# Adaptive layer-norm transformer block with banded attention and top-two expert routing

A Trainium2 kernel in Tile, and a series of changes to it. Each change is traced through the code, then its result is given.

The kernel walks 64 `steps`, written here as (b,u) for 16 batches of 4 query blocks, and calls `between` at places 0 to 3 of each to interleave attention with projection, finishing and expert work. The first 14 batches form five groups: route computes row positions r.pos, scatter writes scaled rows to a DRAM table by indirect DMAs from GpSimd, and quads of 128-row tiles pass beat_a, beat_b and beat_c. combined then gathers each row's two expert results and adds them into `out`. Scatter and combined share the two entries that `window` holds at place 0 of a step or in a `tick` of the closing loop, scatter being served first; the last two batches run through every expert in that loop. Tile slots and Tile's semaphores order all of it, inside `tc.manual_schedule()`.

## The inputs

The reference program's inputs, by name, type and shape:

~~~text
L0_attn_x: float32 [16, 512, 128]
L0_attn_wq: float32 [128, 128]
L0_attn_bq: float32 [128]
L0_attn_wk: float32 [128, 128]
L0_attn_bk: float32 [128]
L0_attn_wv: float32 [128, 128]
L0_attn_bv: float32 [128]
L0_attn_wo: float32 [128, 128]
L0_attn_bo: float32 [128]
L0_ffn_gate_w: float32 [8, 128]
L0_ffn_w1: float32 [8, 128, 128]
L0_ffn_w2: float32 [8, 128, 128]
L0_ffn_w3: float32 [8, 128, 128]
L0_ffn_w1s: float32 [1, 128, 128]
L0_ffn_w2s: float32 [1, 128, 128]
L0_ffn_w3s: float32 [1, 128, 128]
L0_c: float32 [16, 128]
L0_wmod: float32 [128, 768]
~~~

## The kernel

This version passes the check below. Parts that the changes do not touch are left out, as marked.

~~~python
import math
from contextlib import ExitStack
import numpy as np
import concourse.bass as bass
import concourse.tile as tile
from concourse import mybir
from concourse._compat import with_exitstack
F32 = mybir.dt.float32
BF16 = mybir.dt.bfloat16
I32 = mybir.dt.int32
AF = mybir.ActivationFunctionType
ALU = mybir.AluOpType
AX = mybir.AxisListType
PSUM = bass.MemoryType.PSUM
DRAM = bass.MemoryType.DRAM
P = 128
B, S, D = 16, 512, 128
H, DH, WINDOW = 16, 8, 32
E = 8
NT = S // P
QB = 64
NB = S // QB
QM = 32
KM = QM + 2 * WINDOW
U = 128
NU = S // U
G, J = 4, 4
SP = S + 2 * WINDOW
EPS = 1e-5
SCALE = DH ** -0.5
NEG = -1e30
GROUPS = (3, 3, 3, 3, 2)
SORTED = sum(GROUPS)
MAX_T = 4 * max(GROUPS)
QUAD = 4
def quads_of(nb):
    return -(-(2 * nb * NT + E - 1) // QUAD)
MAX_R = QUAD * quads_of(max(GROUPS))
@with_exitstack
def adaln_block(ctx: ExitStack, tc: tile.TileContext, x, wq, bq, wk, bk, wv, bv, wo, bo,
                gate_w, w1, w2, w3, w1s, w2s, w3s, c, wmod, k_wide, k_onehot, out):
    nc = tc.nc
    const = ctx.enter_context(tc.tile_pool(name="const", bufs=1))
    dram = ctx.enter_context(tc.tile_pool(name="dram", bufs=1, space=DRAM))
    x_p = ctx.enter_context(tc.tile_pool(name="x", bufs=6))
    wk_p = ctx.enter_context(tc.tile_pool(name="wk", bufs=3))
    def mm(o, lhsT, rhs, start=True, stop=True):
        nc.tensor.matmul(o, lhsT, rhs, start=start, stop=stop)
    small = const.tile([27, D], F32, name="small")
    nc.scalar.dma_start(out=small[0:16, :], in_=c)
    setup = ctx.enter_context(tc.tile_pool(name="setup", bufs=1))
    wmod_sb = wk_p.tile([P, QUAD, 3 * D], F32, tag="wg", name="wmod_sb", bufs=3).rearrange("p k c -> p (k c)")[:, 0 : 6 * D]
    nc.scalar.dma_start(out=wmod_sb, in_=wmod)
    n_first = 140
    wide_1 = const.tile([P, n_first], F32, name="wide_1")
# ... lines 56 to 60 left out
    def load_x(b):
        if b < B:
            xs[b] = x_p.tile([P, NT, D], F32, tag="x", name=f"x{b}")
            nc.sync.dma_start(out=xs[b], in_=x[b].rearrange("(t p) d -> p t d", p=P))
    load_x(0)
    w_in_all = wk_p.tile([P, QUAD, D], F32, tag="xg", name="w_in", bufs=3)
# ... lines 67 to 77 left out
    packed = const.tile([P, k_onehot.shape[1]], BF16, name="packed")
# ... lines 79 to 95 left out
    wide_2 = const.tile([P, k_wide.shape[1] - n_first], F32, name="wide_2")
# ... lines 97 to 102 left out
    bo_rows = setup.tile([B, D], F32, name="bo_rows")
    nc.sync.dma_start(out=bo_rows, in_=bo.unsqueeze(0).to_broadcast([B, D]))
    ws_sb = const.tile([P, 3, D], F32, name="ws_sb")
    w1s_sb, w3s_sb, w2s_sb = (ws_sb[:, n, :] for n in range(3))
    experts = dram.tile([E, P, 3 * D], F32, name="experts")
    apart = const.tile([1, 1], F32, name="apart")
    zero = const.tile([P, D], F32, name="zero")
    neg_half = const.tile([P, NT], F32, name="neg_half")
    NPC = 5
    pieces_of = [const.tile([P, 4, G, 32], BF16, name=f"pieces{n}") for n in range(NPC)]
    NVO = 3
    v_own_of = [const.tile([P, 2, 4 * 8 * 32 + 16], F32, name=f"v_own{n}") for n in range(NVO)]
    smallT = const.tile([P, 27], F32, name="smallT")
    modT = const.tile([P, 6, B], F32, name="modT")
    wT = [const.tile([P, D], F32, name=f"wT{n}") for n in range(4)]
# ... lines 118 to 120 left out
    mod_rows = dram.tile([B, 5, D], F32, name="mod_rows")
    def mod(m, b):
        return modT[:, m, b : b + 1]
    def rows_of(b, m0, m1, t):
        nc.sync.dma_start(
            out=t, in_=mod_rows[b : b + 1, m0:m1, :].rearrange("b m d -> b (m d)").to_broadcast([P, (m1 - m0) * D])
        )
    first_of = [sum(GROUPS[:g]) for g in range(len(GROUPS))] + list(range(SORTED, B))
    group_of = [g for g, nb in enumerate((*GROUPS, *[1] * (B - SORTED))) for _ in range(nb)]
    scores = [const.tile([P, nb * NT, E], F32, name=f"scores{g}") for g, nb in enumerate(GROUPS)]
    scores += [const.tile([P, NT, E], F32, name=f"scores_all{b}") for b in range(SORTED, B)]
    table = [dram.tile([MAX_R * P, D], F32, name=f"table{n}") for n in range(2)]
    result = [dram.tile([quads_of(nb) * QUAD * P, D], F32, name=f"result{g}") for g, nb in enumerate(GROUPS)]
    with ExitStack() as c1:
        act = c1.enter_context(tc.tile_pool(name="act", bufs=2))
        tiny = c1.enter_context(tc.tile_pool(name="tiny", bufs=4))
        ps_s = c1.enter_context(tc.tile_pool(name="ps_s", bufs=3, space=PSUM))
        ps_m = c1.enter_context(tc.tile_pool(name="ps_m", bufs=2, space=PSUM))
        def misc(name):
            return ps_m.tile([P, 512], F32, tag="m", name=name)
        def moments(b, name):
            stats = tiny.tile([P, NT, 6], F32, tag="stats", name=f"stats_{name}")
            mv = tiny.tile([P, NT, 2], F32, tag="mv", name=f"mv_{name}")
# ... lines 144 to 147 left out
            veps = tiny.tile([P, NT], F32, tag="veps", name=f"veps_{name}")
            rstd = tiny.tile([P, NT], F32, tag="rstd", name=f"rstd_{name}")
            shift = tiny.tile([P, NT], F32, tag="shift", name=f"shift_{name}")
# ... lines 151 to 155 left out
        def normalized(b, name, rstd, shift):
            xn = wk_p.tile([P, NT, D], F32, tag="xn", name=f"xn_{name}", bufs=1)
            for t in range(NT):
                nc.scalar.activation(
                    xn[:, t, :], xs[b][:, t, :], AF.Identity, bias=shift[:, t : t + 1], scale=rstd[:, t : t + 1]
                )
            return xn
        def transposed_to(ps, src):
            for t in range(NT):
                nc.tensor.transpose(ps[:, t * P : (t + 1) * P], src[:, t, :], ident)
        def padded(tag, b):
            t = act.tile([P, SP], F32, tag=tag, name=f"{tag}_{b}")
            nc.gpsimd.memset(t[:, 0:WINDOW], 0.0)
            nc.gpsimd.memset(t[:, SP - WINDOW : SP], 0.0)
            return t
        def turned_once(n, w):
            ps = misc(f"w_{n}")
            nc.tensor.transpose(ps[:, 0:D], w, ident)
            nc.vector.tensor_copy(wT[n], ps[:, 0:D])
        def modulated(m0, m1):
            ps = misc(f"mod_{m0}")
            for m in range(m0, m1):
                mm(ps[:, (m - m0) * B : (m - m0 + 1) * B], wmod_sb[:, m * D : (m + 1) * D], smallT[:, 0:B])
            nc.vector.tensor_copy(modT[:, m0:m1, :].rearrange("p m b -> p (m b)"), ps[:, 0 : (m1 - m0) * B])
        def before_first():
            half = setup.tile([B, D], F32, name="half")
# ... lines 182 to 192 left out
        def zero_but_ones(t):
            nc.gpsimd.memset(t, 0.0)
            nc.gpsimd.memset(
                t[:, :, 0 : 4 * 8 * 32].rearrange("p s (m c) -> p s m c", c=32)[:, :, :, DH : DH + 1], 1.0
            )
        def operands():
            for t in v_own_of[:2]:
                zero_but_ones(t)
            for t in pieces_of[:2]:
                nc.gpsimd.tensor_copy(t.rearrange("p i g r -> p (i g r)"), pieces_0)
        def more_operands():
            for t in pieces_of[2:]:
                nc.gpsimd.tensor_copy(t.rearrange("p i g r -> p (i g r)"), pieces_0)
            zero_but_ones(v_own_of[2])
            nc.gpsimd.memset(zero, 0.0)
        def gate(t, shape, name):
            mag = setup.tile(shape, F32, name=f"mag_{name}")
            nc.vector.scalar_tensor_tensor(mag, t, -1.0, t, ALU.mult, ALU.max)
            nc.vector.tensor_scalar_max(mag, mag, 0.25)
            sign = setup.tile(shape, F32, name=f"sign_{name}")
            nc.vector.tensor_scalar(sign, t, 0.0, 2.0, ALU.is_ge, ALU.mult)
            nc.vector.scalar_tensor_tensor(t, sign, -1.0, mag, ALU.add, ALU.mult)
        def before_second():
# ... lines 216 to 219 left out
            rows = wk_p.tile([P, QUAD, 3 * D], F32, tag="wg", name="setup_rows", bufs=3).rearrange("p k c -> p (k c)")[0:B, 0 : 5 * D]
# ... lines 221 to 227 left out
            wo_pairs = wk_p.tile([P, QUAD, D], F32, tag="xg", name="wo_pairs", bufs=3)[:, 0, :]
# ... lines 229 to 233 left out
            bv_c = setup.tile([P, B], F32, name="bv_c")
# ... lines 235 to 243 left out
        def experts_and_zeros():
            for n, w in enumerate((w1, w3, w2)):
                nc.sync.dma_start(out=experts[:, :, n * D : (n + 1) * D], in_=w)
                yield
            for t in table:
                for n in range(0, MAX_R, 8):
                    nc.sync.dma_start(
                        out=t.rearrange("(r p) d -> p r d", p=P)[:, n : n + 8, :],
                        in_=zero.unsqueeze(1).to_broadcast([P, 8, D]),
                    )
                    yield
        class Batch:
            pass
        def project(b):
# ... lines 258 to 269 left out
            qT = wk_p.tile([P, S], F32, tag="qT", name=f"qT_{b}", bufs=1)
            nc.scalar.activation(qT, ps, AF.Identity, bias=bq_c)
            m.q_own = act.tile([P, S // QM, J, QM], F32, tag="q_own", name=f"q_own_{b}")
            def separate(j):
                scaled = nc.vector.tensor_scalar_mul if b == 0 and j % 2 else nc.scalar.mul
                scaled(m.q_own[:, :, j, :], qT.rearrange("p (i q) -> p i q", q=QM), head_of_row[:, j : j + 1])
# ... lines 276 to 301 left out
        def edge(u):
            return 0 if u == 0 else 2 if u == NU - 1 else 1
        spare = []
        def score_banks(name):
            t = [ps_s.tile([P, 2, 512], F32, tag="s", name=f"{name}_{n}") for n in range(2)]
            return t, [t[g // 2][:, g % 2, :] for g in range(G)]
        def row_max(b, u, kT, q_own):
            neg = tiny.tile([P, 4, G], F32, tag="neg", name=f"neg_{b}_{u}")
# ... lines 310 to 333 left out
        def shifts(b, u, pieces):
            ps = misc(f"neg_{b}_{u}")
            for i in range(4):
                mm(ps[:, i * P : (i + 1) * P], pieces[:, i].rearrange("p g r -> p (g r)"), ident_bf)
            sh = wk_p.tile([P, 512], BF16, tag="sh", name=f"sh_{b}_{u}")
            nc.scalar.copy(sh, ps)
            return sh
        def weights(b, u, kT, q_own, sh):
# ... lines 342 to 356 left out
            w = wk_p.tile([P, G, 512], F32, tag="w", name=f"w_{b}_{u}", bufs=2)
            def exp(n):
                nc.scalar.activation(w[:, 2 * n : 2 * n + 2, :], tiles[n], AF.Exp, scale=SCALE)
            exp(0)
            return w, lambda: exp(1)
        def average(b, u, w, v_own):
            t = spare.pop() if spare else ps_s.tile([P, 2, 512], F32, tag="s", name=f"o_{b}_{u}")
            spare.clear()
            w = w.rearrange("p g (a h j q) -> p g a h j q", a=2, h=2, j=J)
            for a in range(2):
                c = slice(4 * KM + a * QB, 4 * KM + (a + 1) * QB)
                v, m0 = v_own[2 * u + a]
                for s in range(2):
                    for n in range(2):
                        for g in range(G):
                            k0 = s * 4 * 8 * 32 + (m0 + 2 * g + n) * 32
                            mm(t[32 * g : 32 * g + 32, n, c], v[:, k0 : k0 + 32], w[:, g, a, :, 2 * n + s, :],
                               start=s == 0, stop=s == 1)
            raw = wk_p.tile([P, 2, U], F32, tag="raw", name=f"raw_{b}_{u}", bufs=2)
            nc.scalar.copy(raw, t[:, :, 4 * KM : 4 * KM + U])
            return raw
        def divide(b, u, raw, o):
            ps = misc(f"raw_{b}_{u}")
            for n in range(2):
                nc.tensor.transpose(ps[:, n * P : (n + 1) * P], raw[:, n, :], ident)
            both = ps[:, 0 : 2 * P].rearrange("p (k c) -> p k c", c=16)
            rec = tiny.tile([P, H], F32, tag="rec", name=f"rec_{b}_{u}", bufs=2)
            nc.vector.reciprocal(rec, both[:, :, DH])
            nc.vector.tensor_tensor(
                o[:, u, :].rearrange("p (k c) -> p k c", c=DH), both[:, :, 0:DH],
                rec.unsqueeze(2).to_broadcast([P, H, DH]), ALU.mult,
            )
        def load_rows(b):
            m = made[b]
            m.rows = wk_p.tile([P, 5, D], F32, tag="mb", name=f"mb_{b}", bufs=2)
            rows_of(b, 0, 5, m.rows.rearrange("p m d -> p (m d)"))
        def prepare(b):
            m = made[b]
            m.woT = wk_p.tile([P, D], F32, tag="wog", name=f"wog_{b}", bufs=2)
            nc.gpsimd.tensor_tensor(m.woT, woT, m.rows[:, 0, :], ALU.mult)
            nc.gpsimd.tensor_tensor(xs[b], xs[b], m.rows[:, 1, :].unsqueeze(1).to_broadcast([P, NT, D]), ALU.add)
        def finish(b):
# ... lines 399 to 402 left out
            oT = wk_p.tile([P, S], F32, tag="oT", name=f"oT_{b}", bufs=1)
# ... lines 404 to 414 left out
            h2 = h2_of[b] = wk_p.tile([P, NT, D], F32, tag="h2", name=f"h2_{b}", bufs=4)
# ... lines 416 to 420 left out
            h2T = h2T_of[b] = wk_p.tile([P, S], F32, tag="h2T", name=f"h2T_{b}", bufs=2)
# ... lines 422 to 440 left out
            y = wk_p.tile([P, S], F32, tag="y", name=f"ysg_{b}", bufs=2)
# ... lines 442 to 449 left out
        def gated(name, both, w_silu, w_mul):
            t = ps_s.tile([P, 2, 512], F32, tag="s", name=f"uv_{name}")
            both(t[:, 0, :], w_silu)
            both(t[:, 1, :], w_mul)
            a = wk_p.tile([P, 512], F32, tag="g", name=f"g_{name}", bufs=2)
            nc.scalar.activation(a, t[:, 0, :], AF.Tanh, scale=0.5)
            nc.vector.scalar_tensor_tensor(a, a, 1.0, t[:, 0, :], ALU.add, ALU.mult)
            h = wk_p.tile([P, 512], F32, tag="h", name=f"h_{name}", bufs=2)
            nc.vector.scalar_tensor_tensor(h, a, 0.5, t[:, 1, :], ALU.mult, ALU.mult)
            return h
        def choices(new, sc, n, top, one):
            def bc(t):
                return t.unsqueeze(2).to_broadcast([P, n, E])
            def best(p, k):
                m = top[:, k, :]
                nc.vector.tensor_reduce(m, p, AX.X, ALU.max)
                eq = new("r_eq", ["n", E])
                nc.vector.tensor_tensor(eq, p, bc(m), ALU.is_equal)
                nc.vector.tensor_tensor(eq, eq, rank.unsqueeze(1).to_broadcast([P, n, E]), ALU.mult)
                first = new("r_first", ["n"])
                nc.vector.tensor_reduce(first, eq, AX.X, ALU.max)
                one.append(new(f"r_one{k}", ["n", E]))
                nc.vector.tensor_tensor(one[k], eq, bc(first), ALU.is_equal)
            m = new("r_m", ["n"])
            nc.vector.tensor_reduce(m, sc, AX.X, ALU.max)
            nc.vector.tensor_tensor(sc, sc, bc(m), ALU.subtract)
            yield
            nc.scalar.activation(sc, sc, AF.Exp)
            yield
            tot = new("r_tot", ["n"])
            nc.vector.tensor_reduce(tot, sc, AX.X, ALU.add)
            nc.vector.reciprocal(tot, tot)
            nc.vector.tensor_tensor(sc, sc, bc(tot), ALU.mult)
            best(sc, 0)
            yield
            rest = new("r_rest", ["n", E])
            nc.vector.scalar_tensor_tensor(rest, one[0], -2.0, sc, ALU.mult, ALU.add)
            best(rest, 1)
        def maker(n, nr, g):
            def new(tag, shape, dtype=F32, bufs=1):
                most = math.prod({"n": MAX_T, "r": MAX_R}.get(k, k) for k in shape)
                shape = [{"n": n, "r": nr}.get(k, k) for k in shape]
                t = tiny.tile([P, most], dtype, tag=tag, name=f"{tag}_{g}", bufs=bufs)[:, 0 : math.prod(shape)]
                if len(shape) == 1:
                    return t
                names = "abc"[: len(shape)]
                return t.rearrange(
                    f"p ({' '.join(names)}) -> p {' '.join(names)}", **{x: k for x, k in zip(names[1:], shape[1:])}
                )
            return new
        scores_T = {}
        def scores_of(b):
            sc = scores[group_of[b]]
            new = maker(NT, 1, group_of[b])
            one = []
            yield from choices(new, sc, NT, new("r_top", [2, "n"], bufs=3), one)
            nc.vector.tensor_tensor(one[0], one[0], one[1], ALU.add)
            nc.vector.tensor_tensor(sc, sc, one[0], ALU.mult)
            p = tiny.tile([P, NT, 3, E], BF16, tag="r_pieces", name=f"r_pieces_{b}", bufs=2)
            for k in range(3):
                nc.vector.tensor_copy(p[:, :, k, :], sc)
                if k < 2:
                    nc.vector.tensor_tensor(sc, sc, p[:, :, k, :], ALU.subtract)
            yield
            ps = misc(f"scT_{b}")
            for t in range(NT):
                mm(ps[0 : 3 * E, t * P : (t + 1) * P], p[:, t].rearrange("p k e -> p (k e)"), ident_bf)
            sT = tiny.tile([3 * E, S], BF16, tag="scT", name=f"scT_{b}", bufs=2)
# ... lines 518 to 520 left out
        def route(g):
            nb, b0 = GROUPS[g], first_of[g]
            n, nr, n_e = nb * NT, quads_of(nb) * QUAD, 4 * nb
            sc = scores[g]
            new = maker(n, nr, g)
            r = sorts[g] = Batch()
            r.top = new("r_top", [2, "n"], bufs=3)
            one = []
            yield from choices(new, sc, n, r.top, one)
            mk = new("r_mk", ["n", E], BF16)
            nc.vector.tensor_tensor(mk, one[0], one[1], ALU.add)
            cnt = new("r_cnt", [E])
            nc.vector.tensor_reduce(cnt, mk.rearrange("p n e -> p e n"), AX.X, ALU.add)
            cnt_b = new("r_cntb", [E], BF16)
            nc.vector.tensor_copy(cnt_b, cnt)
            yield
            yield
            ps = misc(f"rk_{g}")
            mm(ps[:, 0 : n * E], before, mk.rearrange("p n e -> p (n e)"), stop=n == 1)
            for k in range(1, n):
                mm(ps[:, k * E : n * E], ones, mk[:, 0 : n - k].rearrange("p n e -> p (n e)"), start=False, stop=k == n - 1)
            mm(ps[:, 256 : 256 + E], ones, cnt_b)
            cmp_ = new("r_cmp", [E, 16])[:, :, 0:n_e]
            nc.vector.tensor_tensor(
                cmp_, ps[:, 256 : 256 + E].unsqueeze(2).to_broadcast([P, E, n_e]),
                full[:, 0:n_e].unsqueeze(1).to_broadcast([P, E, n_e]), ALU.is_gt,
            )
            tiles = new("r_tiles", [E])
            nc.vector.tensor_reduce(tiles, cmp_, AX.X, ALU.add)
            sq = new("r_sq", [E, E])
            nc.vector.tensor_tensor(sq, upto, tiles.unsqueeze(1).to_broadcast([P, E, E]), ALU.mult)
            ends = new("r_ends", [E])
            nc.vector.tensor_reduce(ends, sq, AX.X, ALU.add)
            start = new("r_start", [E])
            nc.vector.tensor_tensor(start, ends, tiles, ALU.subtract)
            slot = new("r_slot", ["n", E])
            nc.vector.scalar_tensor_tensor(
                slot, start.unsqueeze(1).to_broadcast([P, n, E]), float(P),
                ps[:, 0 : n * E].rearrange("p (n e) -> p n e", e=E), ALU.mult, ALU.add,
            )
            yield
            pos = new("r_pos", [2, "n"])
            for k in range(2):
                nc.vector.tensor_tensor(one[k], one[k], slot, ALU.mult)
                nc.vector.tensor_reduce(pos[:, k, :], one[k], AX.X, ALU.add)
            r.pos = new("r_posi", [2, "n"], I32, bufs=5)
            nc.vector.tensor_copy(r.pos, pos)
            past = new("r_past", ["r", E - 1])
            nc.vector.tensor_tensor(
                past, ends[:, 0 : E - 1].unsqueeze(1).to_broadcast([P, nr, E - 1]),
                count[:, 0:nr].unsqueeze(2).to_broadcast([P, nr, E - 1]), ALU.is_le,
            )
            expert = new("r_expert", ["r"])
            nc.vector.tensor_reduce(expert, past, AX.X, ALU.add)
            r.expert = new("r_experti", ["r"], I32, bufs=3)
            nc.vector.tensor_copy(r.expert, expert)
            scatters.append(scatter(g))
            yield
        def scatter(g):
            r = sorts[g]
            r.stored = []
            def scaled_rows(b, k):
                rows = wk_p.tile([P, NT, D], F32, tag="rows", name=f"rows_{b}_{k}", bufs=2)
                n0 = (b - first_of[g]) * NT
                nc.vector.tensor_tensor(
                    rows, h2_of[b], r.top[:, k, n0 : n0 + NT].unsqueeze(2).to_broadcast([P, NT, D]), ALU.mult
                )
                return rows
            todo = [(b, k) for b in range(first_of[g], first_of[g] + GROUPS[g]) for k in range(2)]
            ahead = scaled_rows(*todo[0])
            yield
            for i, (b, k) in enumerate(todo):
                rows, n0 = ahead, (b - first_of[g]) * NT
                for t in range(NT):
                    while t % 2 == 0 and not two_free():
                        yield
                    nc.gpsimd.memset(apart, 0.0)
                    stored = nc.gpsimd.indirect_dma_start(
                        out=table[g % 2][:, :],
                        out_offset=bass.IndirectOffsetOnAxis(ap=r.pos[:, k, n0 + t : n0 + t + 1], axis=0),
                        in_=rows[:, t, :], in_offset=None,
                    ).ins
                    tc.declare_no_dep(stored, group=f"stored{g}", reason="other rows")
                    tc.add_to_no_dep_group(f"stored{g}", stored)
                    r.stored.append(stored)
                if i + 1 < len(todo):
                    ahead = scaled_rows(*todo[i + 1])
            yield
        sorts, scatters = {}, []
        n_places, window = [0], []
        def two_free():
            if not window:
                return False
            raw = window.pop()
            if raw is not None:
                nc.gpsimd.tensor_copy(apart, raw[0:1, 0, 0:1])
            return True
        def fetch_rows(g, q):
            r = sorts[g]
            x = wk_p.tile([P, QUAD, D], F32, tag="xg", name=f"xg_{g}_{q}", bufs=3)
            load = nc.sync.dma_start(
                out=x, in_=table[g % 2].rearrange("(t p) d -> p t d", p=P)[:, q * QUAD : (q + 1) * QUAD, :]
            ).ins
            for stored in r.stored:
                tc.add_manual_dep(
                    load, stored.name,
                    mybir.DependencyInfo(mybir.DependencyClass.Sync, mybir.DependencyReason.DATA), reason="rows",
                )
            return x
        def fetch_weights(g, q):
            w = wk_p.tile([P, QUAD, 3 * D], F32, tag="wg", name=f"wg_{g}_{q}", bufs=3)
            for k in range(QUAD):
                s = q * QUAD + k
                e = nc.sync.value_load(sorts[g].expert[0:1, s : s + 1], min_val=0, max_val=E - 1)
                nc.sync.dma_start(out=w[:, k, :], in_=experts[bass.ds(e, 1)].rearrange("e p c -> p (e c)"))
            return w
        def turned(g, q, x):
            ps = misc(f"xT_{g}_{q}")
            transposed_to(ps, x)
            xT = wk_p.tile([P, 512], F32, tag="xT", name=f"xT_{g}_{q}", bufs=2)
            nc.scalar.copy(xT, ps)
            return xT
        def hidden(g, q, xT, w):
            def both(o, n):
                for k in range(QUAD):
                    mm(o[:, k * P : (k + 1) * P], w[:, k, n * D : (n + 1) * D], xT[:, k * P : (k + 1) * P])
            return gated(f"{g}_{q}", both, 0, 1)
        def outcome(g, q, h, w):
            ps = misc(f"ye_{g}_{q}")
            for k in range(QUAD):
                mm(ps[:, k * D : (k + 1) * D], h[:, k * P : (k + 1) * P], w[:, k, 2 * D : 3 * D])
            y = wk_p.tile([P, QUAD, D], F32, tag="ye", name=f"ye_{g}_{q}", bufs=2)
            nc.scalar.copy(y.rearrange("p k d -> p (k d)"), ps)
            nc.scalar.dma_start(
                out=result[g].rearrange("(t p) d -> p t d", p=P)[:, q * QUAD : (q + 1) * QUAD, :], in_=y
            )
        def combined(g, b):
            r = sorts[g]
            ys = []
            for k in range(2):
                y = None
                for t in range(NT):
                    while t % 2 == 0 and not two_free():
                        yield
                    if y is None:
                        y = wk_p.tile([P, NT, D], F32, tag="yg", name=f"yg_{b}_{k}", bufs=4)
                    s = (b - first_of[g]) * NT + t
                    nc.gpsimd.indirect_dma_start(
                        out=y[:, t, :], out_offset=None, in_=result[g][:, :],
                        in_offset=bass.IndirectOffsetOnAxis(ap=r.pos[:, k, s : s + 1], axis=0),
                    )
                ys.append(y)
            gb = wk_p.tile([P, D], F32, tag="gb", name=f"gb_{b}", bufs=2)
            rows_of(b, 4, 5, gb)
            xb = wk_p.tile([P, NT, D], F32, tag="xb", name=f"xb_{b}", bufs=2)
            x_dram = out[b].rearrange("(t p) d -> p t d", p=P)
            nc.sync.dma_start(out=xb, in_=x_dram)
            yield
            yield
            yield
            nc.vector.tensor_tensor(ys[0], ys[0], ys[1], ALU.add)
            nc.vector.tensor_tensor(ys[0], ys[0], gb.unsqueeze(1).to_broadcast([P, NT, D]), ALU.mult)
            nc.vector.tensor_tensor(xb, ys[0], xb, ALU.add)
            yield
            yield
            nc.sync.dma_start(out=x_dram, in_=xb)
        def combine(g):
            active, todo, n = [], list(range(first_of[g], first_of[g] + GROUPS[g])), 0
            while active or todo:
                if todo and n % 4 == 0:
                    active.append(combined(g, todo.pop(0)))
                n += 1
                active = [a for a in active if next(a, 0) is None]
                yield
        def scaled(b, e):
            if e == E:
                return h2T_of[b]
            ps = misc(f"b_{b}_{e}")
            mm(ps, onehot[:, e, :], scores_T[b])
            xe = wk_p.tile([P, S], F32, tag="rows", name=f"xe_{b}_{e}", bufs=2)
            nc.vector.tensor_tensor(xe, ps, h2T_of[b], ALU.mult)
            return xe
        def matrices(e):
            if e == E:
                return w1s_sb, w3s_sb, w2s_sb
            return [every[e // 4][:, e % 4, n * D : (n + 1) * D] for n in range(3)]
        def load_every(n):
            w = wk_p.tile([P, G, 512], F32, tag="w", name=f"every{n}", bufs=2)
            nc.sync.dma_start(out=w[:, :, 0 : 3 * D], in_=experts[4 * n : 4 * n + 4].rearrange("e p c -> p e c"))
            every.append(w)
        def added(b, e, h):
            mm(sums[b % 2], matrices(e)[2], h, start=e == E, stop=e == E - 1)
        def stored(b):
            y = wk_p.tile([P, S], F32, tag="y", name=f"ya_{b}", bufs=2)
            nc.scalar.mul(y, sums[b % 2], mod(5, b))
            yield
            ps = misc(f"yaT_{b}")
            for t in range(NT):
                nc.tensor.transpose(ps[:, t * P : (t + 1) * P], y[:, t * P : (t + 1) * P], ident)
            flat = xs[b].rearrange("p t d -> p (t d)")
            nc.vector.tensor_tensor(flat, ps, flat, ALU.add)
            nc.sync.dma_start(out=out[b].rearrange("(t p) d -> p t d", p=P), in_=xs[b])
        every, sums = [], []
        FETCH = 2
        stream = [(g, q) for g, nb in enumerate(GROUPS) for q in range(quads_of(nb))]
        fetched, in_a, in_b, combines = [], [], [], []
        n_fetched, n_done, n_sorted = [0], [0], [0]
        def fetch_some():
            while n_fetched[0] < len(stream) and len(fetched) < FETCH:
                g, q = stream[n_fetched[0]]
                if g >= n_sorted[0]:
                    return
                fetched.append((g, q, fetch_rows(g, q), fetch_weights(g, q), n_places[0]))
                n_fetched[0] += 1
        def beat_c():
            if in_b and n_places[0] - in_b[0][4] >= 2:
                g, q, h, w, _ = in_b.pop(0)
                outcome(g, q, h, w)
                n_done[0] += 1
                if q == quads_of(GROUPS[g]) - 1:
                    combines.append(combine(g))
        def beat_b():
            if in_a and n_places[0] - in_a[0][4] >= 3:
                g, q, xT, w, _ = in_a.pop(0)
                in_b.append((g, q, hidden(g, q, xT, w), w, n_places[0]))
        def beat_a():
            if fetched and n_places[0] - fetched[0][4] >= 6:
                g, q, x, w, _ = fetched.pop(0)
                in_a.append((g, q, turned(g, q, x), w, n_places[0]))
        def combining():
            while combines:
                if next(combines[0], 0) is None:
                    return
                combines.pop(0)
        def routing():
            for g, r in list(routes.items()):
                if next(r, 0) is None and g < len(GROUPS):
                    return
        def scattering():
            if scatters and next(scatters[0], 0) is not None:
                scatters.pop(0)
                n_sorted[0] += 1
        raw_of = []
        AHEAD = 3
        steps = [(b, u) for b in range(B) for u in range(NU)]
        made, maxima = {}, {}
        projects, values, finishes, routes = {}, {}, {}, {}
        def projecting(b):
            if b < B:
                if b not in projects:
                    projects[b] = project(b)
                    values[b] = project_v(b)
                next(projects[b], None)
        def projecting_v(b):
            if b < B:
                next(values[b], None)
        def finishing(b):
            if 0 <= b < B and b in finishes:
                next(finishes[b], None)
        def finished(b):
            if 0 <= b < SORTED and group_of[b] not in routes and b == first_of[group_of[b]] + GROUPS[group_of[b]] - 1:
                routes[group_of[b]] = route(group_of[b])
        places = {
            (0, 0): [lambda b: load_x(b + 3), lambda b: b or projecting(2)],
            (0, 1): [lambda b: late(beat_b, b), lambda b: finishing(b - 2)],
            (0, 2): [lambda b: late(beat_a, b), lambda b: finishing(b - 1), lambda b: projecting(b + 2)],
            (0, 3): [lambda b: late(beat_c, b), lambda b: finishing(b - 1)],
            (1, 0): [lambda b: projecting(b + 2)],
            (1, 1): [lambda b: beat_b()],
            (1, 2): [lambda b: beat_a(), lambda b: finishing(b - 2)],
            (1, 3): [lambda b: beat_c(), lambda b: b and load_rows(b), lambda b: finishing(b - 1),
                     lambda b: finishing(b - 1)],
            (2, 0): [lambda b: projecting_v(b + 1)],
            (2, 1): [lambda b: beat_b(), lambda b: finishing(b - 1)],
            (2, 2): [lambda b: beat_a(), lambda b: finishing(b - 1), lambda b: finished(b - 1)],
            (2, 3): [lambda b: beat_c(), lambda b: b or load_rows(b), lambda b: projecting(b + 2)],
            (3, 0): [lambda b: projecting_v(b + 1), lambda b: projecting(b + 2)],
            (3, 1): [lambda b: beat_b(), lambda b: prepare(b)],
            (3, 2): [lambda b: beat_a(), lambda b: projecting(b + 2)],
            (3, 3): [lambda b: beat_c(), lambda b: projecting(b + 3)],
        }
        def late(beat, b):
            if b >= B - 3:
                beat()
        def between(b, u, n):
            for f in places.get((u, n), []):
                f(b)
            if n != 1 or b == B - 1:
                routing()
            if n == 0 and raw_of:
                window[:] = [None, raw_of[-1]]
                scattering()
                combining()
                window.clear()
            elif n == 3:
                combining()
            n_places[0] += 1
            fetch_some()
        def look_ahead(n):
            if n < len(steps):
                b, u = steps[n]
                maxima[b, u] = row_max(b, u, made[b].kT, made[b].q_own)
        def transposed(n):
            if n < len(steps):
                maxima[steps[n]] = shifts(*steps[n], maxima[steps[n]])
        def divided(step, raw):
            b, u = step[0:2]
            divide(b, u, raw, made[b].o)
            if u == NU - 1:
                finishes[b] = finish(b)
        with tc.manual_schedule():
            nc.gpsimd.memset(neg_half, -0.5)
            projecting(0)
            before_first()
            operands()
            for _ in range(5):
                projecting(0)
            look_ahead(0)
            projecting(1)
            projecting_v(0)
            projecting_v(0)
            look_ahead(1)
            projecting(1)
            more_operands()
            transposed(0)
            projecting(1)
            look_ahead(2)
            projecting(1)
            once = before_second()
            copies = experts_and_zeros()
            spare.clear()
            pending = None
            for n, (b, u) in enumerate(steps):
                m = made[b]
                if u == 0:
                    m.o = act.tile([P, NT, D], F32, tag="o", name=f"o_{b}")
                w, other_half = weights(b, u, m.kT, m.q_own, maxima.pop((b, u)))
                if pending is not None:
                    raw = average(*pending)
                    raw_of[:] = [raw]
                transposed(n + 1)
                other_half()
                between(b, u, 0)
                if n == 0:
                    projecting(1)
                between(b, u, 1)
                if n == 0:
                    projecting(1)
                if pending is not None:
                    divided(pending, raw)
                look_ahead(n + AHEAD)
                between(b, u, 2)
                if n < 3:
                    next(once, None)
                next(copies, None)
                between(b, u, 3)
                pending = (b, u, w, m.v_own)
            beat_c()
            beat_b()
            divided(pending, average(*pending))
            for n in range(2):
                load_every(n)
            units = [(b, e) for b in range(SORTED, B) for e in (E, *range(E))]
            t = ps_s.tile([P, 2, 512], F32, tag="s", name="sums")
            sums += [t[:, n, :] for n in range(2)]
            x_next = h_last = None
            stores = []
            def tick():
                for b in range(B - 3, B):
                    finishing(b)
                routing()
                window[:] = [None, None]
                scattering()
                combining()
                window.clear()
                n_places[0] += 2
                fetch_some()
            while units or x_next or h_last or stores or len(stream) > n_done[0] or combines:
                tick()
                beat_a()
                stores = [r for r in stores if next(r, 0) is None]
                x_now, x_next = x_next, None
                if units and units[0][0] in h2T_of and (units[0][1] == E or units[0][0] in scores_T):
                    x_next = (*units[0], scaled(*units.pop(0)))
                beat_b()
                h_now = None
                if x_now:
                    b, e, xe = x_now
                    h_now = b, e, gated(f"all_{b}_{e}", lambda o, n: mm(o, matrices(e)[n], xe), 0, 1)
                tick()
                beat_c()
                if h_last:
                    added(*h_last)
                    if h_last[1] == E - 1:
                        stores.append(stored(h_last[0]))
                h_last = h_now
            assert n_done[0] == len(stream) and not combines
def _constants():
    import ml_dtypes
    p = np.arange(P)
    head_of_row = (p[:, None] % 32) // DH == np.arange(J)
    rank = np.broadcast_to(8.0 - np.arange(E), (P, E))
    wide = np.concatenate(
        [
            np.eye(P),
            rank,
            head_of_row,
            np.broadcast_to(np.tril(np.ones((E, E))).reshape(1, -1), (P, E * E)),
            np.broadcast_to(np.arange(P), (P, P)),
            np.broadcast_to(np.arange(16) * P, (P, 16)),
        ],
        1,
    ).astype(np.float32)
    query_of = p[:, None] % 32 == p % 32
    q, k = p[:, None] % 32, np.arange(KM)
    near = (k >= q) & (k <= q + 2 * WINDOW)
    band_m = np.broadcast_to(near[:, None, None, :], (P, 3, 4, KM)).copy()
    band_m[:, 0, 0] &= k >= WINDOW
    band_m[:, 2, 3] &= k < QM + WINDOW
    q, k = np.arange(QB)[:, None], p
    near = (k >= q) & (k <= q + 2 * WINDOW)
    band_w = np.tile(np.where(near, 0.0, NEG).reshape(2, 32, P).transpose(1, 0, 2), (G, 1, 1))
    add_w = np.zeros((G, 32, 3, P))
    add_w[:, 0:3] = 1.0
    add_w[:, 3, 0] = np.where(k < WINDOW, NEG, 0.0)
    add_w[:, 4, 2] = np.where(k >= P - WINDOW, NEG, 0.0)
    pieces_0 = np.zeros((P, 4, G, 32))
    pieces_0[:, 0:2, :, 3] = 1.0
    pieces_0[:, 2:4, :, 4] = 1.0
    onehot = np.zeros((P, E, P))
    onehot[: 3 * E] = np.tile(np.eye(E), (3, 1))[:, :, None]
    packed = np.concatenate(
        [
            np.eye(P),
            query_of,
            np.where(band_m, 0.0, NEG).reshape(P, -1),
            band_w.reshape(P, -1),
            add_w.reshape(P, -1),
            pieces_0.reshape(P, -1),
            np.triu(np.ones((P, P)), 1),
            np.ones((P, P)),
            onehot.reshape(P, -1),
        ],
        1,
    ).astype(ml_dtypes.bfloat16)
    return np.ascontiguousarray(wide), np.ascontiguousarray(packed)
_INS = ["L0_attn_x", "L0_attn_wq", "L0_attn_bq", "L0_attn_wk", "L0_attn_bk", "L0_attn_wv",
        "L0_attn_bv", "L0_attn_wo", "L0_attn_bo", "L0_ffn_gate_w", "L0_ffn_w1", "L0_ffn_w2",
        "L0_ffn_w3", "L0_ffn_w1s", "L0_ffn_w2s", "L0_ffn_w3s", "L0_c", "L0_wmod"]
def kernel(**inputs):
# ... lines 971 to 976 left out
    for name, a in given:
        a = np.ascontiguousarray(a)
        arrays[f"in_{name}_dram"] = a
        args.append(
            nc.dram_tensor(f"in_{name}_dram", a.shape, mybir.dt.from_np(a.dtype), kind="ExternalInput").ap()
        )
    args.append(nc.dram_tensor("out_0_dram", (B, S, D), F32, kind="ExternalOutput").ap())
# ... lines 984 to 988 left out
~~~

## The check

Each version is built for the chip and then run in the instruction-level simulator with its race detector on. The run must end, and the outputs must be finite and agree with the reference within bounds. A version can fail by a data race (a PSUM bank conflict among them), a semaphore race, a deadlock, NaN or inf, wrong values, a read of memory that it has not written, or a refusal by the build. The simulator fills memory that was never written with NaN and refuses most reads of bytes that still belong to an earlier tile. Tile gives a tile its slot at its first write; tiles of one tag take their slots in the order in which the code first writes them, while other ready work may be reordered; a deadlock over slots is found when the kernel is built.

## Change 1, to the kernel above

~~~diff
--- before.py
+++ after.py
@@ -502,7 +502,7 @@
             sc = scores[group_of[b]]
             new = maker(NT, 1, group_of[b])
             one = []
-            yield from choices(new, sc, NT, new("r_top", [2, "n"], bufs=3), one)
+            yield from choices(new, sc, NT, new("r_top", [2, "n"]), one)
             nc.vector.tensor_tensor(one[0], one[0], one[1], ALU.add)
             nc.vector.tensor_tensor(sc, sc, one[0], ALU.mult)
             p = tiny.tile([P, NT, 3, E], BF16, tag="r_pieces", name=f"r_pieces_{b}", bufs=2)
@@ -524,7 +524,7 @@
             sc = scores[g]
             new = maker(n, nr, g)
             r = sorts[g] = Batch()
-            r.top = new("r_top", [2, "n"], bufs=3)
+            r.top = new("r_top", [2, "n"])
             one = []
             yield from choices(new, sc, n, r.top, one)
             mk = new("r_mk", ["n", E], BF16)
@@ -563,7 +563,7 @@
             for k in range(2):
                 nc.vector.tensor_tensor(one[k], one[k], slot, ALU.mult)
                 nc.vector.tensor_reduce(pos[:, k, :], one[k], AX.X, ALU.add)
-            r.pos = new("r_posi", [2, "n"], I32, bufs=5)
+            r.pos = new("r_posi", [2, "n"], I32, bufs=3)
             nc.vector.tensor_copy(r.pos, pos)
             past = new("r_past", ["r", E - 1])
             nc.vector.tensor_tensor(
@@ -579,32 +579,28 @@
         def scatter(g):
             r = sorts[g]
             r.stored = []
-            def scaled_rows(b, k):
-                rows = wk_p.tile([P, NT, D], F32, tag="rows", name=f"rows_{b}_{k}", bufs=2)
+            for b in range(first_of[g], first_of[g] + GROUPS[g]):
                 n0 = (b - first_of[g]) * NT
-                nc.vector.tensor_tensor(
-                    rows, h2_of[b], r.top[:, k, n0 : n0 + NT].unsqueeze(2).to_broadcast([P, NT, D]), ALU.mult
-                )
-                return rows
-            todo = [(b, k) for b in range(first_of[g], first_of[g] + GROUPS[g]) for k in range(2)]
-            ahead = scaled_rows(*todo[0])
-            yield
-            for i, (b, k) in enumerate(todo):
-                rows, n0 = ahead, (b - first_of[g]) * NT
-                for t in range(NT):
-                    while t % 2 == 0 and not two_free():
-                        yield
-                    nc.gpsimd.memset(apart, 0.0)
-                    stored = nc.gpsimd.indirect_dma_start(
-                        out=table[g % 2][:, :],
-                        out_offset=bass.IndirectOffsetOnAxis(ap=r.pos[:, k, n0 + t : n0 + t + 1], axis=0),
-                        in_=rows[:, t, :], in_offset=None,
-                    ).ins
-                    tc.declare_no_dep(stored, group=f"stored{g}", reason="other rows")
-                    tc.add_to_no_dep_group(f"stored{g}", stored)
-                    r.stored.append(stored)
-                if i + 1 < len(todo):
-                    ahead = scaled_rows(*todo[i + 1])
+                for k in range(2):
+                    rows = None
+                    for t in range(NT):
+                        while t % 2 == 0 and not two_free():
+                            yield
+                        if rows is None:
+                            rows = wk_p.tile([P, NT, D], F32, tag="rows", name=f"rows_{b}_{k}", bufs=2)
+                            nc.gpsimd.tensor_tensor(
+                                rows, h2_of[b], r.top[:, k, n0 : n0 + NT].unsqueeze(2).to_broadcast([P, NT, D]),
+                                ALU.mult,
+                            )
+                        nc.gpsimd.memset(apart, 0.0)
+                        stored = nc.gpsimd.indirect_dma_start(
+                            out=table[g % 2][:, :],
+                            out_offset=bass.IndirectOffsetOnAxis(ap=r.pos[:, k, n0 + t : n0 + t + 1], axis=0),
+                            in_=rows[:, t, :], in_offset=None,
+                        ).ins
+                        tc.declare_no_dep(stored, group=f"stored{g}", reason="other rows")
+                        tc.add_to_no_dep_group(f"stored{g}", stored)
+                        r.stored.append(stored)
             yield
         sorts, scatters = {}, []
         n_places, window = [0], []
@@ -733,7 +729,7 @@
                 fetched.append((g, q, fetch_rows(g, q), fetch_weights(g, q), n_places[0]))
                 n_fetched[0] += 1
         def beat_c():
-            if in_b and n_places[0] - in_b[0][4] >= 2:
+            if in_b and n_places[0] - in_b[0][4] >= 3:
                 g, q, h, w, _ = in_b.pop(0)
                 outcome(g, q, h, w)
                 n_done[0] += 1
@@ -812,8 +808,6 @@
                 scattering()
                 combining()
                 window.clear()
-            elif n == 3:
-                combining()
             n_places[0] += 1
             fetch_some()
         def look_ahead(n):
@@ -858,16 +852,16 @@
                 if pending is not None:
                     raw = average(*pending)
                     raw_of[:] = [raw]
+                other_half()
                 transposed(n + 1)
-                other_half()
                 between(b, u, 0)
+                if pending is not None:
+                    divided(pending, raw)
                 if n == 0:
                     projecting(1)
                 between(b, u, 1)
                 if n == 0:
                     projecting(1)
-                if pending is not None:
-                    divided(pending, raw)
                 look_ahead(n + AHEAD)
                 between(b, u, 2)
                 if n < 3:
~~~

The change gives r_top one slot and r_posi three, moves scatter's row scaling from the Vector engine to GpSimd at the point of use, holds beat_c back a place, drops one combining call per step, and reorders other_half and divided. Two things are to be checked: whether r_top's single slot suffices for scatter(g) and later route or scores_of calls, and whether each r_posi slot outlasts combined's reads.

Route(4) is made at (14,2) place 2. With routing at places 0, 2 and 3, its third `next`, where `best(sc, 0)` writes r_top, falls at (14,3) place 0. Scatter(3) last reads r.top at (14,2) place 0. `routing` returns while route(4) yields, so a scores_of write comes later still. Route(4) finds the slot free.

Its seventh `next`, at (15,0) place 1, copies into r_posi on VectorE; groups 1 to 3 hold the three slots. A step gives two `two_free` entries and a combined needs four, so groups 0 and 1 need 12 steps. Group 0's eighth beat_b is at (8,3); with `>= 3` that quad's beat_c comes at (9,1), so combine(0) starts at (9,2). Scatter(2) takes (10,1) to (11,2), scatter(3) (13,1) to (14,2), leaving 3 + 6 + 2 = 11 steps through (15,0).

From (15,1) scatter(4) is served first, with group 4's r.pos as offsets. The Trainium skill (PSUM — Partial Sum Buffer) calls GpSimd's queue strict FIFO: group 1's last gathers wait for these scatters, the scatters for the copy, the copy for the gathers.

Verdict: it deadlocks.

Result: the version deadlocked.

~~~text
DeadlockException: Deadlock detected!
Tile r_posi_4_11226 (needed by I-11227, InstTensorCopy from kernel.py::567) is waiting for a slot of tag 'r_posi' of pool 'tiny' (bufs=3); all of that tag's slots are held by r_posi_1_4765, r_posi_2_7185, r_posi_3_9663.
Tile t_15_1_1_11295 (needed by I-11298, InstMatmult from kernel.py::48) is waiting for a slot of tag 's' of pool 'ps_s' (bufs=3); all of that tag's slots are held by s_15_3_0_11235, s_15_3_1_11236, t_15_1_0_11294.
If the tiles on a line above must be live at the same time, raise bufs= for their tag or give some of them another tag.
  line 978, in kernel: with tile.TileContext(nc) as tc:
~~~

## Change 2, to the kernel above

This one passes the check and is taken as given; a later change starts from it.

~~~diff
--- before.py
+++ after.py
@@ -733,7 +733,7 @@
                 fetched.append((g, q, fetch_rows(g, q), fetch_weights(g, q), n_places[0]))
                 n_fetched[0] += 1
         def beat_c():
-            if in_b and n_places[0] - in_b[0][4] >= 2:
+            if in_b and n_places[0] - in_b[0][4] >= 3:
                 g, q, h, w, _ = in_b.pop(0)
                 outcome(g, q, h, w)
                 n_done[0] += 1
@@ -805,15 +805,13 @@
         def between(b, u, n):
             for f in places.get((u, n), []):
                 f(b)
-            if n != 1 or b == B - 1:
+            if n < 3 or b == B - 1:
                 routing()
             if n == 0 and raw_of:
                 window[:] = [None, raw_of[-1]]
                 scattering()
                 combining()
                 window.clear()
-            elif n == 3:
-                combining()
             n_places[0] += 1
             fetch_some()
         def look_ahead(n):
@@ -861,13 +859,13 @@
                 transposed(n + 1)
                 other_half()
                 between(b, u, 0)
+                if pending is not None:
+                    divided(pending, raw)
                 if n == 0:
                     projecting(1)
                 between(b, u, 1)
                 if n == 0:
                     projecting(1)
-                if pending is not None:
-                    divided(pending, raw)
                 look_ahead(n + AHEAD)
                 between(b, u, 2)
                 if n < 3:
~~~

## Change 3, to the kernel above

~~~diff
--- before.py
+++ after.py
@@ -684,14 +684,13 @@
             yield
             yield
             nc.sync.dma_start(out=x_dram, in_=xb)
-        def combine(g):
-            active, todo, n = [], list(range(first_of[g], first_of[g] + GROUPS[g])), 0
-            while active or todo:
-                if todo and n % 4 == 0:
-                    active.append(combined(g, todo.pop(0)))
-                n += 1
-                active = [a for a in active if next(a, 0) is None]
-                yield
+        waiting, active, calls = [], [], [0]
+        def combining():
+            if waiting and calls[0] >= 4:
+                active.append(combined(*waiting.pop(0)))
+                calls[0] = 0
+            calls[0] += 1
+            active[:] = [a for a in active if next(a, 0) is None]
         def scaled(b, e):
             if e == E:
                 return h2T_of[b]
@@ -723,7 +722,7 @@
         every, sums = [], []
         FETCH = 2
         stream = [(g, q) for g, nb in enumerate(GROUPS) for q in range(quads_of(nb))]
-        fetched, in_a, in_b, combines = [], [], [], []
+        fetched, in_a, in_b = [], [], []
         n_fetched, n_done, n_sorted = [0], [0], [0]
         def fetch_some():
             while n_fetched[0] < len(stream) and len(fetched) < FETCH:
@@ -738,7 +737,7 @@
                 outcome(g, q, h, w)
                 n_done[0] += 1
                 if q == quads_of(GROUPS[g]) - 1:
-                    combines.append(combine(g))
+                    waiting.extend((g, b) for b in range(first_of[g], first_of[g] + GROUPS[g]))
         def beat_b():
             if in_a and n_places[0] - in_a[0][4] >= 3:
                 g, q, xT, w, _ = in_a.pop(0)
@@ -747,11 +746,6 @@
             if fetched and n_places[0] - fetched[0][4] >= 6:
                 g, q, x, w, _ = fetched.pop(0)
                 in_a.append((g, q, turned(g, q, x), w, n_places[0]))
-        def combining():
-            while combines:
-                if next(combines[0], 0) is None:
-                    return
-                combines.pop(0)
         def routing():
             for g, r in list(routes.items()):
                 if next(r, 0) is None and g < len(GROUPS):
@@ -895,7 +889,7 @@
                 window.clear()
                 n_places[0] += 2
                 fetch_some()
-            while units or x_next or h_last or stores or len(stream) > n_done[0] or combines:
+            while units or x_next or h_last or stores or len(stream) > n_done[0] or waiting or active:
                 tick()
                 beat_a()
                 stores = [r for r in stores if next(r, 0) is None]
@@ -908,13 +902,13 @@
                     b, e, xe = x_now
                     h_now = b, e, gated(f"all_{b}_{e}", lambda o, n: mm(o, matrices(e)[n], xe), 0, 1)
                 tick()
-                beat_c()
                 if h_last:
                     added(*h_last)
                     if h_last[1] == E - 1:
                         stores.append(stored(h_last[0]))
+                beat_c()
                 h_last = h_now
-            assert n_done[0] == len(stream) and not combines
+            assert n_done[0] == len(stream)
 def _constants():
     import ml_dtypes
     p = np.arange(P)
~~~

The change replaces the per-group combine generators with one waiting queue that starts a combined at most every fourth combining call across groups, and puts beat_c after added in the closing loop. Two things are to be checked: whether the yg, gb and xb slots suffice when combined runs of different groups overlap, and whether both h slots come free in order with added ahead of outcome.

combined claims xb by `nc.sync.dma_start(out=xb, in_=x_dram)` in the call that ends its gathers and stores it five calls later. Its gathers need two calls with a full `window`. Scatter(3) uses up steps (13,2) to (14,3); combined(1, 5), first in `active`, takes (15,0) and (15,1); scatter(4) takes (15,2), (15,3) and ticks 1 and 2. Meanwhile `calls[0] >= 4` counts calls, not progress: it starts batches 6, 7 and 8 at place 3 of (14,2), (15,0) and (15,2).

The three then gather back to back, in ticks 3 and 4, 5 and 6, 7 and 8. Batch 6 does its adds in tick 7, which frees its yg and gb in time, but its store is written in tick 9. In tick 8 batch 8's load wants a third xb slot of two. SyncE keeps the written order, so the load blocks the queue holding the store that would free the slot.

For h, `added` and `outcome` both read on TensorE after the second tick; the swap changes only which slot returns first.

Verdict: it deadlocks.

Result: the version deadlocked.

~~~text
DeadlockException: Deadlock detected!
Tile xb_8_12333 (needed by I-12334, InstDMACopy from kernel.py::677) is waiting for a slot of tag 'xb' of pool 'wk' (bufs=2); all of that tag's slots are held by xb_6_12071, xb_7_12202.
If the tiles on a line above must be live at the same time, raise bufs= for their tag or give some of them another tag.
  line 978, in kernel: with tile.TileContext(nc) as tc:
~~~

## Change 4, on top of change 2

~~~diff
--- before.py
+++ after.py
@@ -502,7 +502,7 @@
             sc = scores[group_of[b]]
             new = maker(NT, 1, group_of[b])
             one = []
-            yield from choices(new, sc, NT, new("r_top", [2, "n"], bufs=3), one)
+            yield from choices(new, sc, NT, new("r_top", [2, "n"]), one)
             nc.vector.tensor_tensor(one[0], one[0], one[1], ALU.add)
             nc.vector.tensor_tensor(sc, sc, one[0], ALU.mult)
             p = tiny.tile([P, NT, 3, E], BF16, tag="r_pieces", name=f"r_pieces_{b}", bufs=2)
@@ -524,7 +524,7 @@
             sc = scores[g]
             new = maker(n, nr, g)
             r = sorts[g] = Batch()
-            r.top = new("r_top", [2, "n"], bufs=3)
+            r.top = new("r_top", [2, "n"])
             one = []
             yield from choices(new, sc, n, r.top, one)
             mk = new("r_mk", ["n", E], BF16)
@@ -563,7 +563,7 @@
             for k in range(2):
                 nc.vector.tensor_tensor(one[k], one[k], slot, ALU.mult)
                 nc.vector.tensor_reduce(pos[:, k, :], one[k], AX.X, ALU.add)
-            r.pos = new("r_posi", [2, "n"], I32, bufs=5)
+            r.pos = new("r_posi", [2, "n"], I32, bufs=3)
             nc.vector.tensor_copy(r.pos, pos)
             past = new("r_past", ["r", E - 1])
             nc.vector.tensor_tensor(
@@ -781,23 +781,24 @@
             if 0 <= b < SORTED and group_of[b] not in routes and b == first_of[group_of[b]] + GROUPS[group_of[b]] - 1:
                 routes[group_of[b]] = route(group_of[b])
         places = {
-            (0, 0): [lambda b: load_x(b + 3), lambda b: b or projecting(2)],
-            (0, 1): [lambda b: late(beat_b, b), lambda b: finishing(b - 2)],
-            (0, 2): [lambda b: late(beat_a, b), lambda b: finishing(b - 1), lambda b: projecting(b + 2)],
-            (0, 3): [lambda b: late(beat_c, b), lambda b: finishing(b - 1)],
-            (1, 0): [lambda b: projecting(b + 2)],
-            (1, 1): [lambda b: beat_b()],
-            (1, 2): [lambda b: beat_a(), lambda b: finishing(b - 2)],
-            (1, 3): [lambda b: beat_c(), lambda b: b and load_rows(b), lambda b: finishing(b - 1),
-                     lambda b: finishing(b - 1)],
-            (2, 0): [lambda b: projecting_v(b + 1)],
-            (2, 1): [lambda b: beat_b(), lambda b: finishing(b - 1)],
-            (2, 2): [lambda b: beat_a(), lambda b: finishing(b - 1), lambda b: finished(b - 1)],
-            (2, 3): [lambda b: beat_c(), lambda b: b or load_rows(b), lambda b: projecting(b + 2)],
-            (3, 0): [lambda b: projecting_v(b + 1), lambda b: projecting(b + 2)],
-            (3, 1): [lambda b: beat_b(), lambda b: prepare(b)],
+            (0, 0): [lambda b: load_x(b + 3), lambda b: projecting(b + 2), lambda b: late(beat_c, b)],
+            (0, 1): [lambda b: finishing(b - 2), lambda b: late(beat_b, b)],
+            (0, 2): [lambda b: finishing(b - 1), lambda b: late(beat_a, b), lambda b: combining()],
+            (0, 3): [lambda b: finishing(b - 2), lambda b: projecting(b + 2), lambda b: combining()],
+            (1, 0): [lambda b: beat_c(), lambda b: finishing(b - 1), lambda b: projecting_v(b + 1)],
+            (1, 1): [lambda b: beat_b(), lambda b: combining()],
+            (1, 2): [lambda b: beat_a(), lambda b: projecting(b + 2)],
+            (1, 3): [lambda b: finishing(b - 1), lambda b: combining()],
+            (2, 0): [lambda b: beat_c(), lambda b: finishing(b - 1)],
+            (2, 1): [lambda b: beat_b(), lambda b: combining()],
+            (2, 2): [lambda b: beat_a(), lambda b: finishing(b - 1)],
+            (2, 3): [lambda b: load_rows(b), lambda b: projecting(b + 2), lambda b: finishing(b - 1),
+                     lambda b: combining()],
+            (3, 0): [lambda b: beat_c(), lambda b: projecting_v(b + 1), lambda b: finished(b - 1),
+                     lambda b: projecting(b + 2)],
+            (3, 1): [lambda b: beat_b(), lambda b: prepare(b), lambda b: combining()],
             (3, 2): [lambda b: beat_a(), lambda b: projecting(b + 2)],
-            (3, 3): [lambda b: beat_c(), lambda b: projecting(b + 3)],
+            (3, 3): [lambda b: combining()],
         }
         def late(beat, b):
             if b >= B - 3:
~~~

The change cuts r_top from three slots to one and r_posi from five to three, and rewrites the places table, adding combining calls and moving the projecting, finishing and beat calls. Two things are to be checked: whether combined(g) has finished reading r.pos before route(g+3) claims its r_posi slot, and whether scatter(g)'s last read of r.top precedes the next r_top write by route or scores_of.

Route(4) is made at (14,3) place 0, so its seventh `next`, the r_posi copy on VectorE, falls at (15,0) place 3. Groups 1 to 3 hold the three slots. The added combining calls run with `window` empty, so a combined still needs two steps and groups 0 and 1 need 12. Group 0's last beat_c is at (9,2), where combine(0) starts. Scatter(2) takes (10,2) to (11,3), scatter(3) (13,2) to (14,3): 11 steps are free through (15,0), and (12,2) goes unused while combine(0) has yet to store.

So combined(1, 5) gathers k = 0 at (15,1), and k = 1 only after scatter(4)'s four rounds, which begin at (15,2) and take group 4's r.pos as offsets. On GpSimd the gathers wait behind the scatters, the scatters wait for the copy, and the copy waits for the gathers to release group 1's slot.

Scatter(3) last reads r.top at (14,2), scaling its sixth rows; route(4) writes r_top at (14,3) place 2. A scores_of write follows only once route(4) ends, behind the blocked copy.

Verdict: it deadlocks.

Result: the version deadlocked.

~~~text
DeadlockException: Deadlock detected!
Tile r_posi_4_11308 (needed by I-11309, InstTensorCopy from kernel.py::567) is waiting for a slot of tag 'r_posi' of pool 'tiny' (bufs=3); all of that tag's slots are held by r_posi_1_4805, r_posi_2_7243, r_posi_3_9791.
Tile neg_15_3_11495 (needed by I-11496, InstMatmult from kernel.py::48) is waiting for a slot of tag 'm' of pool 'ps_m' (bufs=2); all of that tag's slots are held by raw_15_0_11424, y_14_11382.
If the tiles on a line above must be live at the same time, raise bufs= for their tag or give some of them another tag.
  line 983, in kernel: with tile.TileContext(nc) as tc:
~~~
